# Gate-weight broadcast and expert-bias product in the second half, moved to three-part bf16 matmuls

A Trainium2 kernel in raw Bass, reviewed for correctness before it was run.

## The reference

~~~python
import numpy as np
import jax
import jax.numpy as jnp
def _softmax(x, axis=-1):
    return jax.nn.softmax(x, axis=axis)
def _gelu(x):
    return jax.nn.gelu(x, approximate=True)
def _silu(x):
    return jax.nn.silu(x)
def _sigmoid(x):
    return jax.nn.sigmoid(x)
def _layernorm(x, axis=-1, eps=1e-05):
    m = jnp.mean(x, axis=axis, keepdims=True)
    v = jnp.var(x, axis=axis, keepdims=True)
    return (x - m) / jnp.sqrt(v + eps)
def _scatter_add(tgt, idx, src, axis=0):
    return tgt.at[idx].add(src)
def _segment_sum(src, seg, n):
    return jax.ops.segment_sum(src, seg, n)
kernel_name = 'mk_gnn_ffn_d1_gnn_r8_a1a64c'
def setup_inputs(seed: int=0):
    np.random.seed(seed)
    _w = jnp.asarray
    def _rec_inputs():
        import jax
        import jax.numpy as jnp
        _gk = jax.random.key(seed)
        x = -0.0003713 + 1 * jax.random.normal(jax.random.fold_in(_gk, 1), (12500, 256), jnp.float32)
        _s = jax.random.randint(jax.random.fold_in(_gk, 2), (100000,), 0, 12500, jnp.int32)
        _d = jax.random.randint(jax.random.fold_in(_gk, 3), (100000,), 0, 12500, jnp.int32)
        _loop = jnp.arange(12500, dtype=jnp.int32)
        src = jnp.concatenate([_s, _d, _loop])
        dst = jnp.concatenate([_d, _s, _loop])
        _o = jnp.argsort(dst, stable=True)
        src = src[_o]
        dst = dst[_o]
        edge_attr_32 = 0.000189758 + 1.00013 * jax.random.normal(jax.random.fold_in(_gk, 11), (212500, 32), jnp.float32)
        return (x, src, dst, edge_attr_32)
    x, src, dst, edge_attr_32 = _rec_inputs()
    def _L0_gnn_setup():
        import jax, jax.numpy as jnp
        import numpy as np
        N_NODES = 6250
        N_EDGES = 200000
        IN_CH = 256
        ADAPTER = 64
        EDGE_DIM = 32
        key = jax.random.key(seed)
        ks = jax.random.split(key, 12)
        s = lambda k, shape: jax.random.normal(k, shape, dtype=jnp.float32) * 0.05
        x = jax.random.normal(ks[0], (N_NODES, IN_CH), dtype=jnp.float32)
        edge_index = jax.random.randint(ks[1], (2, N_EDGES), 0, N_NODES, dtype=jnp.int64)
        edge_attr = jax.random.normal(ks[2], (N_EDGES, EDGE_DIM), dtype=jnp.float32)
        return {'x': x, 'edge_index': edge_index, 'edge_attr': edge_attr, 'W_down': s(ks[3], (ADAPTER, IN_CH)), 'b_down': jnp.zeros((ADAPTER,), jnp.float32), 'W_time': s(ks[4], (ADAPTER, EDGE_DIM)), 'b_time': jnp.zeros((ADAPTER,), jnp.float32), 'W_fusion': s(ks[5], (ADAPTER, 2 * ADAPTER)), 'b_fusion': jnp.zeros((ADAPTER,), jnp.float32), 'W_up': s(ks[6], (IN_CH, ADAPTER)), 'b_up': jnp.zeros((IN_CH,), jnp.float32)}
    _L0_gnn_all = _L0_gnn_setup()
    _L0_gnn_in = {k: v for k, v in _L0_gnn_all.items() if k in ('W_down', 'b_down', 'W_time', 'b_time', 'W_fusion', 'b_fusion', 'W_up', 'b_up')}
    del _L0_gnn_all
    def _L0_ffn_setup():
        import jax, jax.numpy as jnp
        import numpy as np
        B, A = (512, 8)
        IN, OUT = (256, 256)
        SH1, SH2 = (256, 128)
        EH1, EH2 = (128, 64)
        E, TOPK = (4, 2)
        def _shared_mlp(x, W1, b1, W2, b2, W3, b3):
            h = jax.nn.relu(x @ W1 + b1)
            h = jax.nn.relu(h @ W2 + b2)
            return h @ W3 + b3
        def _experts_mlp(x, eW1, eb1, eW2, eb2, eW3, eb3):
            h = jax.nn.relu(jnp.einsum('baf,efh->ebah', x, eW1) + eb1[:, None, None, :])
            h = jax.nn.relu(jnp.einsum('ebah,ehg->ebag', h, eW2) + eb2[:, None, None, :])
            o = jnp.einsum('ebag,ego->ebao', h, eW3) + eb3[:, None, None, :]
            return jnp.moveaxis(o, 0, -1)
        key = jax.random.key(seed)
        ks = jax.random.split(key, 16)
        s = 0.05
        return {'x': jax.random.normal(ks[0], (B, A, IN), jnp.float32), 'sW1': jax.random.normal(ks[1], (IN, SH1), jnp.float32) * s, 'sb1': jnp.zeros((SH1,), jnp.float32), 'sW2': jax.random.normal(ks[2], (SH1, SH2), jnp.float32) * s, 'sb2': jnp.zeros((SH2,), jnp.float32), 'sW3': jax.random.normal(ks[3], (SH2, OUT), jnp.float32) * s, 'sb3': jnp.zeros((OUT,), jnp.float32), 'eW1': jax.random.normal(ks[4], (E, IN, EH1), jnp.float32) * s, 'eb1': jnp.zeros((E, EH1), jnp.float32), 'eW2': jax.random.normal(ks[5], (E, EH1, EH2), jnp.float32) * s, 'eb2': jnp.zeros((E, EH2), jnp.float32), 'eW3': jax.random.normal(ks[6], (E, EH2, OUT), jnp.float32) * s, 'eb3': jnp.zeros((E, OUT), jnp.float32), 'gW': jax.random.normal(ks[7], (IN, E), jnp.float32) * s, 'gb': jnp.zeros((E,), jnp.float32)}
    _L0_ffn_all = _L0_ffn_setup()
    _L0_ffn_in = {k: v for k, v in _L0_ffn_all.items() if k in ('sW1', 'sb1', 'sW2', 'sb2', 'sW3', 'sb3', 'eW1', 'eb1', 'eW2', 'eb2', 'eW3', 'eb3', 'gW', 'gb')}
    del _L0_ffn_all
    return {'x': x, 'src': src, 'dst': dst, 'edge_attr_32': edge_attr_32, 'L0_gnn_W_down': _L0_gnn_in['W_down'], 'L0_gnn_b_down': _L0_gnn_in['b_down'], 'L0_gnn_W_time': _L0_gnn_in['W_time'], 'L0_gnn_b_time': _L0_gnn_in['b_time'], 'L0_gnn_W_fusion': _L0_gnn_in['W_fusion'], 'L0_gnn_b_fusion': _L0_gnn_in['b_fusion'], 'L0_gnn_W_up': _L0_gnn_in['W_up'], 'L0_gnn_b_up': _L0_gnn_in['b_up'], 'L0_ffn_sW1': _L0_ffn_in['sW1'], 'L0_ffn_sb1': _L0_ffn_in['sb1'], 'L0_ffn_sW2': _L0_ffn_in['sW2'], 'L0_ffn_sb2': _L0_ffn_in['sb2'], 'L0_ffn_sW3': _L0_ffn_in['sW3'], 'L0_ffn_sb3': _L0_ffn_in['sb3'], 'L0_ffn_eW1': _L0_ffn_in['eW1'], 'L0_ffn_eb1': _L0_ffn_in['eb1'], 'L0_ffn_eW2': _L0_ffn_in['eW2'], 'L0_ffn_eb2': _L0_ffn_in['eb2'], 'L0_ffn_eW3': _L0_ffn_in['eW3'], 'L0_ffn_eb3': _L0_ffn_in['eb3'], 'L0_ffn_gW': _L0_ffn_in['gW'], 'L0_ffn_gb': _L0_ffn_in['gb']}
def reference(x, src, dst, edge_attr_32, L0_gnn_W_down, L0_gnn_b_down, L0_gnn_W_time, L0_gnn_b_time, L0_gnn_W_fusion, L0_gnn_b_fusion, L0_gnn_W_up, L0_gnn_b_up, L0_ffn_sW1, L0_ffn_sb1, L0_ffn_sW2, L0_ffn_sb2, L0_ffn_sW3, L0_ffn_sb3, L0_ffn_eW1, L0_ffn_eb1, L0_ffn_eW2, L0_ffn_eb2, L0_ffn_eW3, L0_ffn_eb3, L0_ffn_gW, L0_ffn_gb):
    import jax
    import jax.numpy as jnp
    def _L0_gnn_ref(x, edge_index, edge_attr, W_down, b_down, W_time, b_time, W_fusion, b_fusion, W_up, b_up):
        import jax, jax.numpy as jnp
        import numpy as np
        N_NODES = 6250
        N_EDGES = 200000
        IN_CH = 256
        ADAPTER = 64
        EDGE_DIM = 32
        n = x.shape[0]
        node_feat = jax.nn.relu(x @ W_down.T + b_down)
        time_feat = jax.nn.relu(edge_attr @ W_time.T + b_time)
        src = edge_index[0]
        sums = jax.ops.segment_sum(time_feat, src, num_segments=n)
        counts = jax.ops.segment_sum(jnp.ones((time_feat.shape[0],), jnp.float32), src, num_segments=n)
        node_time_feat = sums / jnp.maximum(counts, 1.0)[:, None]
        combined = jnp.concatenate([node_feat, node_time_feat], axis=-1)
        fused = jax.nn.relu(combined @ W_fusion.T + b_fusion)
        out = fused @ W_up.T + b_up
        return x + out
    def _L0_ffn_ref(x, sW1, sb1, sW2, sb2, sW3, sb3, eW1, eb1, eW2, eb2, eW3, eb3, gW, gb):
        import jax, jax.numpy as jnp
        import numpy as np
        B, A = (512, 8)
        IN, OUT = (256, 256)
        SH1, SH2 = (256, 128)
        EH1, EH2 = (128, 64)
        E, TOPK = (4, 2)
        def _shared_mlp(x, W1, b1, W2, b2, W3, b3):
            h = jax.nn.relu(x @ W1 + b1)
            h = jax.nn.relu(h @ W2 + b2)
            return h @ W3 + b3
        def _experts_mlp(x, eW1, eb1, eW2, eb2, eW3, eb3):
            h = jax.nn.relu(jnp.einsum('baf,efh->ebah', x, eW1) + eb1[:, None, None, :])
            h = jax.nn.relu(jnp.einsum('ebah,ehg->ebag', h, eW2) + eb2[:, None, None, :])
            o = jnp.einsum('ebag,ego->ebao', h, eW3) + eb3[:, None, None, :]
            return jnp.moveaxis(o, 0, -1)
        all_out = _experts_mlp(x, eW1, eb1, eW2, eb2, eW3, eb3)
        shared = _shared_mlp(x, sW1, sb1, sW2, sb2, sW3, sb3)
        gates = jax.nn.softmax(x @ gW + gb, axis=-1)
        topv, topi = jax.lax.top_k(gates, TOPK)
        topw = jax.nn.softmax(topv, axis=-1)
        sel = jnp.take_along_axis(all_out, topi[:, :, None, :], axis=-1)
        gated = jnp.sum(sel * topw[:, :, None, :], axis=-1)
        return shared + gated
    edge_index = jnp.stack([src, dst])
    x = x + _L0_gnn_ref(_layernorm(x, axis=-1), edge_index, edge_attr_32, L0_gnn_W_down, L0_gnn_b_down, L0_gnn_W_time, L0_gnn_b_time, L0_gnn_W_fusion, L0_gnn_b_fusion, L0_gnn_W_up, L0_gnn_b_up)
    x = x + _L0_ffn_ref(_layernorm(x, axis=-1)[None], L0_ffn_sW1, L0_ffn_sb1, L0_ffn_sW2, L0_ffn_sb2, L0_ffn_sW3, L0_ffn_sb3, L0_ffn_eW1, L0_ffn_eb1, L0_ffn_eW2, L0_ffn_eb2, L0_ffn_eW3, L0_ffn_eb3, L0_ffn_gW, L0_ffn_gb)[0]
    return x
_drawn_inputs = setup_inputs
def setup_inputs(seed=0):
    import zlib
    import numpy as np
    out = dict(_drawn_inputs(seed))
    spreads = {'L0_gnn_b_down': (0.0, 2.0),
     'L0_gnn_b_time': (0.0, 2.0),
     'L0_gnn_b_fusion': (0.0, 0.46),
     'L0_gnn_b_up': (0.0, 0.1),
     'L0_ffn_sb1': (0.0, 0.789),
     'L0_ffn_sb2': (0.0, 0.377),
     'L0_ffn_sb3': (0.0, 0.1),
     'L0_ffn_eb1': (0.0, 2.0),
     'L0_ffn_eb2': (0.0, 0.8),
     'L0_ffn_eb3': (0.0, 0.1),
     'L0_ffn_gb': (0.0, 0.708)}
    factors = {'edge_attr_32': 8.0, 'L0_gnn_W_time': 8.0}
    for name, (base, spread) in spreads.items():
        noise = np.random.default_rng([zlib.crc32(name.encode()), seed]).standard_normal(out[name].shape)
        drawn = base * np.exp(spread * noise) if base else spread * noise
        out[name] = jnp.asarray(drawn.astype(out[name].dtype))
    for name, factor in factors.items():
        out[name] = (out[name] * factor).astype(out[name].dtype)
    return out
~~~

## The kernel before

This version passed the check below.

Parts that the change does not touch are left out, as marked.

~~~python
from contextlib import ExitStack
import concourse.bass as bass
import numpy as np
from concourse import mybir
P = 128
class Steps:
    def __init__(self):
        self.value_of = {}
        self.counts = {}
        self.queues = {}
    def engine(self, name, own_sem):
        queue = []
        self.queues[name] = queue
        def do(emit, needs=(), mark=None, sem=None):
            at = own_sem if sem is None else sem
            by = 1 if sem is None else 16
            signalled = mark is not None
            if signalled:
                self.counts[at] = self.counts.get(at, 0) + by
                assert mark not in self.value_of, mark
                self.value_of[mark] = (at, self.counts[at])
            queue.append((needs, emit, at if signalled else None, by))
# ... lines 23 to 27 left out
                at, value = self.value_of[need]
                if seen.get(at, 0) < value:
                    engine.wait_ge(at, value)
                    seen[at] = value
            ins = emit(engine)
            if sem is not None:
                ins.then_inc(sem, by)
def weight_columns(d, a, ed, sh1, sh2, e, h1, h2, out):
    k = d // P
    return {
        "wd": (P, (k, a)), "wt": (ed + 1, (a,)), "wf_node": (a, (a,)), "wf_time": (a, (a,)), "wu": (a + 1, (d,)),
        "w1": (P, (k, sh1)), "w2": (P, (k, sh2)), "w3": (P, (out,)), "we1": (P, (e, k, h1)), "we2": (P, (e, h2)),
        "we3": (P, (e // 2, out)), "b3": (e + 1, (out,)), "wg": (P, (k, e)), "bg": (P, (e,)),
        "b_d": (a, (1,)), "b_f": (a, (1,)), "b_1": (P, (k,)), "b_2": (P, (1,)), "b_e1": (P, (e,)), "b_e2": (P, (e // 2,)),
    }
def gnn_ffn(nc, x, src_t, attr_t, weights, dims, out):
    f32, bf16, i32 = mybir.dt.float32, mybir.dt.bfloat16, mybir.dt.int32
    ALU, ACT, AX = mybir.AluOpType, mybir.ActivationFunctionType, mybir.AxisListType
    N, D = x.shape
    ET = src_t.shape[1]
    D, A, ED, SH1, SH2, E_, H1, H2, OUT = dims
    NT = -(-N // P)
    TG = 5
    EG = ET // TG
    assert TG * NT <= 512 and ET % TG == 0
    LG = 3
    NL = -(-EG // LG)
    R = 2
    CH = R * P
    SH = CH.bit_length() - 1
    CL = 8
    SHARES = (45, 35, 20)
    cuts = [0]
    for share in SHARES[:-1]:
        cuts.append(cuts[-1] + max(LG, EG * share // 100 // LG * LG))
    cuts.append(EG)
    parts = [(cuts[k], cuts[k + 1]) for k in range(len(SHARES))]
    part_of = [k for k, (g0, g1) in enumerate(parts) for _ in range(g0, g1)]
# ... lines 66 to 68 left out
    PT = max(g1 - g0 for g0, g1 in parts) * TG
    ONE, MID, LOW, LO, ROW = A, A + 1, 2 * A + 1, 3 * A + 1, 3 * A + 2
    SW = A + 1
    Z = 64
    TN = 4
    NG = -(-NT // TN)
    K = D // P
    assert (A, D, H1, H2, E_, SH1, SH2, OUT) == (64, 256, 128, 64, 4, 256, 128, 256)
    EPS = 1e-5
    nt = [min(TN, NT - TN * g) for g in range(NG)]
    rows = [[min(P, N - (TN * g + t) * P) for t in range(nt[g])] for g in range(NG)]
    tables = [nc.dram_tensor(f"table{k}", (n * CH, ROW), bf16, kind="Internal").ap() for k, n in enumerate(n_ch)]
    fused_dram = nc.dram_tensor("fused_node", (NG * A, TN * P), f32, kind="Internal").ap()
    x_ln = nc.dram_tensor("x_ln", (NG * P, TN * D), f32, kind="Internal").ap()
    with ExitStack() as ctx:
        def sb(name, shape, dt):
            return ctx.enter_context(nc.sbuf_tensor(name, shape, dt))
        def sem(name):
            return ctx.enter_context(nc.semaphore(name))
        s_pe, s_dve, s_act, s_pool = sem("s_pe"), sem("s_dve"), sem("s_act"), sem("s_pool")
        s_w, s_src, s_zero_tail, s_zero_ends = sem("s_w"), sem("s_src"), sem("s_zero_tail"), sem("s_zero_ends")
        NA, NP, NTB = 3, 6, 3
        s_attr = [sem(f"s_attr{i}") for i in range(NA)]
        s_scatter = [sem(f"s_scatter{i}") for i in range(NP)]
        s_fused = [sem(f"s_fused{i}") for i in range(2)]
        s_fused_in = [sem(f"s_fused_in{i}") for i in range(2)]
# ... lines 95 to 98 left out
        s_out = [sem(f"s_out{i}") for i in range(2)]
        w_all = sb("w_all", list(weights.shape), f32)
        views, at = {}, 0
        for name, (used, shape) in weight_columns(*dims).items():
            free = int(np.prod(shape))
            v = w_all[0:used, at:at + free]
            at += free
            if len(shape) > 1:
                names = "abc"[:len(shape)]
                v = v.rearrange(f"p ({' '.join(names)}) -> p {' '.join(names)}", **dict(zip(names[1:], shape[1:])))
            views[name] = v
        wd, wf_node, wf_time = views["wd"], views["wf_node"], views["wf_time"]
        wt = views["wt"]
        wu = views["wu"]
        w1, w2, w3, wg, bg = views["w1"], views["w2"], views["w3"], views["wg"], views["bg"]
        we1, we2 = views["we1"], views["we2"]
        we3 = views["we3"]
        b3 = views["b3"]
        b_d, b_f, b_1, b_2 = views["b_d"], views["b_f"], views["b_1"], views["b_2"]
        b_e1, b_e2 = views["b_e1"], views["b_e2"]
        iota_row = sb("iota_row", [P, P], f32)
        iota_col = sb("iota_col", [P, 1], f32)
        iota_bf = sb("iota_bf", [P, P], bf16)
        iota_wide = sb("iota_wide", [P, P, CL * R], bf16)
        ident = sb("ident", [P, P], f32)
        before = sb("before", [P, P], bf16)
        notbefore = sb("notbefore", [P, P], bf16)
        ones_bf = sb("ones_bf", [P, P], bf16)
        ones = sb("ones", [P, P], f32)
        eps_col = sb("eps_col", [P, 1], f32)
        first_rank = sb("first_rank", [P, E_], f32)
        sums_all = sb("sums", [P, max(NT * SW, Z * ROW // 2)], f32)
        sums = sums_all[:, 0:NT * SW]
        offs = sb("offs", [1, sum(n_ch)], i32)
        ARENA = 39000
        arena = sb("arena", [P, ARENA], f32)
        top = [0]
        def carve(shape, dt, partitions=P):
            free = int(np.prod(shape))
            words = free if dt != bf16 else (free + 1) // 2
            a = arena[0:partitions, top[0]:top[0] + words]
            top[0] += words
            assert top[0] <= ARENA, top[0]
            if dt != f32:
                a = a.bitcast(dt)[:, 0:free]
            if len(shape) == 1:
                return a
            names = "abcd"[:len(shape)]
            return a.rearrange(f"p ({' '.join(names)}) -> p {' '.join(names)}",
                               **dict(zip(names[1:], shape[1:])))
        src_i = carve([ET], i32)
        hi = carve([ET], bf16)
        lo = carve([ET], bf16)
        thr = carve([NT], f32)
        ge_count = carve([NT + 1], f32)
        tot = carve([NT + 1], f32)
        n_i = carve([NT], i32)
        c_i = carve([NT], i32)
        n_chunks = carve([NT], f32)
        end_chunk = carve([NT], f32)
        first_chunk = carve([NT], f32)
        last_chunk = carve([NT], f32)
        zeros_row = carve([NT], f32)
# ... lines 162 to 166 left out
        attr = [carve([LG * TG * P], f32, ED + 1) for _ in range(NA)]
        pay = [carve([TG, ROW], bf16) for _ in range(NP)]
        pos = [carve([TG], i32) for _ in range(NP)]
        onehot = [carve([TG, NT], bf16) for _ in range(2)]
        picked = carve([TG, NT], f32)
# ... lines 172 to 211 left out
        h1 = carve([K, TN * P], f32)
        h2 = carve([TN * P], f32)
        e1 = carve([E_, TN * P], f32)
        e2r = carve([2, TN * P], f32)
        e2 = carve([2, TN * P], f32)
        lg = carve([TN, E_], f32)
        gm = carve([TN], f32)
        ge = carve([TN, E_], f32)
        sel1 = carve([TN, E_], f32)
        sel2 = carve([TN, E_], f32)
        sc = carve([TN, E_], f32)
        m1 = carve([TN], f32)
        m2 = carve([TN], f32)
        mt = carve([TN], f32)
        wa = carve([TN], f32)
        wb = carve([TN], f32)
        w5 = carve([TN, E_ + 1], f32)
        w_wide = carve([TN, E_ // 2, 2 * H2], f32)
        w5_t = carve([TN * P], f32, E_ + 1)
        o = [carve([TN, D], f32) for _ in range(2)]
        assert max(used_1, top[0]) <= ARENA, (used_1, top[0])
        bank = [ctx.enter_context(nc.psum_tensor(f"bank{i}", [P, 512], f32)) for i in range(8)]
        steps = Steps()
        sp = steps.engine("sp", None)
        pe = steps.engine("pe", s_pe)
        dve = steps.engine("dve", s_dve)
        act = steps.engine("act", s_act)
        pool = steps.engine("pool", s_pool)
        def b3d(a, n, m):
            return a.unsqueeze(2).to_broadcast([a.shape[0], n, m])
        def b3r(a, n, m):
            return a.unsqueeze(1).to_broadcast([a.shape[0], n, m])
        sp(lambda e: e.dma_start(src_i, src_t), mark="src", sem=s_src)
        sp(lambda e: e.dma_start(w_all[:], weights), mark="weights", sem=s_w)
        def load_attr(n):
            first, m = n * LG, min(LG, EG - n * LG)
            needs = [("feat", (n - NA) * LG + LG - 1)] if n >= NA else ["attr_ones"]
            sp(lambda e: e.dma_start(attr[n % NA][0:ED, 0:m * TG * P],
                                     attr_t[:, first * TG * P:(first + m) * TG * P]),
               needs, ("attr", n), s_attr[n % NA])
        dve(lambda e: e.memset(sums_all[:], 0.0), mark="zeros")
        for a in attr:
            dve(lambda e, a=a: e.memset(a[ED:ED + 1, :], 1.0), mark=("attr_ones_", id(a)))
        dve(lambda e: e.memset(ones_bf[:], 1.0), mark="attr_ones")
        dve(lambda e: e.memset(ones[:], 1.0))
        dve(lambda e: e.memset(eps_col[:], EPS))
# ... lines 258 to 260 left out
        for q in pay:
            dve(lambda e, q=q: e.memset(q[:, :, ONE:ONE + 1], 1.0))
        pool(lambda e: e.iota(iota_row[:], pattern=[[1, P]], base=0, channel_multiplier=0,
                              allow_small_or_imprecise_dtypes=True))
        pool(lambda e: e.iota(iota_bf[:], pattern=[[1, P]], base=0, channel_multiplier=0,
                              allow_small_or_imprecise_dtypes=True))
        pool(lambda e: e.iota(iota_col[:], pattern=[[0, 1]], base=0, channel_multiplier=1,
                              allow_small_or_imprecise_dtypes=True))
        pool(lambda e: e.iota(first_rank[:], pattern=[[-1, E_]], base=E_, channel_multiplier=0,
                              allow_small_or_imprecise_dtypes=True))
        pool(lambda e: e.iota(iota_chunk, pattern=[[1, max(n_ch)]], base=0, channel_multiplier=0,
                              allow_small_or_imprecise_dtypes=True), mark="iota")
        dve(lambda e: e.tensor_scalar(thr, iota_row[:, 0:NT], -1.0, 0.5, ALU.mult, ALU.add), ["iota"], "thr")
# ... lines 274 to 409 left out
        BEHIND = max(lag for lag, _ in edge_stages)
        def node_first(a):
# ... lines 412 to 428 left out
            def normed():
                dve(lambda e: e.reciprocal(rs_a[:, 0:n], sd_a[:, 0:n]), [("sd_a", a)], ("rs_a", a))
                for t in range(n):
                    dve(lambda e, t=t: e.tensor_scalar(xn_a[:, t, :], xg[:, t, :], mv_a[:, t, 0:1], rs_a[:, t:t + 1], ALU.subtract, ALU.mult),
                        [("rs_a", a)] + ([("xt_ps", a - 1), ("xs_a", a - 1)] if a else []), ("xn_a", a) if t == n - 1 else None)
                dve(lambda e: e.tensor_tensor(xs_a[:, 0:n, :], xg[:, 0:n, :], xn_a[:, 0:n, :], ALU.add),
                    [("xn_a", a)] + ([("x_ln", a - 1)] if a else []), ("xs_a", a))
                sp(lambda e: e.dma_start(x_ln[a * P:(a + 1) * P, 0:n * D], xs_a[:, 0:n, :].rearrange("p t d -> p (t d)")),
                   [("xs_a", a)], ("x_ln", a), s_xln[a % 2])
            def transposes():
                for k in range(K):
                    for t in range(n):
                        pe(lambda e, k=k, t=t: e.transpose(bank[3 + k][:, t * P:(t + 1) * P], xn_a[:, t, k * P:(k + 1) * P], ident[:]),
                           [("xn_a", a)] + ([("xt_a", a - 1)] if a else []), ("xt_ps", a) if (k, t) == (K - 1, n - 1) else None)
            def evacuate():
                for k in range(K):
                    act(lambda e, k=k: e.activation(xt_a[:, k, 0:w], bank[3 + k][:, 0:w], ACT.Copy),
                        [("xt_ps", a)], ("xt_a", a) if k == K - 1 else None)
            def down():
                for k in range(K):
                    pe(lambda e, k=k: e.matmul(bank[5][0:A, 0:w], wd[:, k, :], xt_a[:, k, 0:w], start=k == 0, stop=k == K - 1),
                       [("xt_a", a)] + ([("fused_a", a - 1)] if a else []), ("down", a) if k == K - 1 else None)
            def down_relu():
                act(lambda e: e.activation(nf_a[:, 0:w], bank[5][0:A, 0:w], ACT.Relu, bias=b_d), [("down", a)], ("nf_a", a))
            def fuse():
                pe(lambda e: e.matmul(bank[5][0:A, 0:w], wf_node, nf_a[:, 0:w], start=True, stop=True), [("nf_a", a)], ("fuse", a))
            def keep():
                act(lambda e: e.activation(fused_a[a % 2][:, 0:w], bank[5][0:A, 0:w], ACT.Identity, bias=b_f),
                    [("fuse", a)] + ([("fused_kept", a - 2)] if a >= 2 else []), ("fused_a", a))
            def store():
                sp(lambda e: e.dma_start(fused_dram[a * A:(a + 1) * A, 0:w], fused_a[a % 2][:, 0:w]), [("fused_a", a)], ("fused_kept", a), s_fused[a % 2])
            return [load, lambda: None, stats, root, normed, transposes, evacuate, down, down_relu, fuse, keep, store]
        period = max(EG // (NG + 1), 1)
        at_group = {}
        for a in range(NG):
            for k, step in enumerate(node_first(a)):
                at_group.setdefault(a * max(period, 11) + k, []).append(step)
        room = max(1, parts[0][1] - 2 * NP - 4)
        per = -(-(NT - 1) * (len(parts) - 1) // room)
        at = NP
        for k in range(1, len(parts)):
            for c in range(1, NT, per):
                at_group.setdefault(at, []).append(lambda k=k, c=c: [sign_count(k, x_) for x_ in range(c, min(c + per, NT))])
                at += 1
            at_group.setdefault(at, []).append(lambda k=k: sizes(k, NT))
        all_zeroed = [("ends", len(parts) - 1)]
        regs = []
        hots = [0]
        def sum_steps(k):
            t0 = sum(loads[:k])
            banks = [6, 7] if k < len(parts) - 1 else [3, 4, 5, 6, 7]
            done = [("scattered", g) for g in range(max(0, parts[k][1] - NP), parts[k][1])]
            def load(n):
                t = t0 + n
                sp(lambda e: e.dma_start(tab[t % NTB], tables[k][n * CL * CH:(n + 1) * CL * CH, :].rearrange("(c p r) w -> p c r w", p=P, r=R)),
                   ([("sum_ps", t - NTB)] if t >= NTB else []) + (done if n == 0 else []), ("tab", t), s_table[t % NTB])
            def make_hot(n):
                t = t0 + n
                two = t % 2
# ... lines 488 to 490 left out
            def ps_of(n, c):
                h = 2 * n + c // 4
                return bank[banks[h % len(banks)]][:, (c % 4) * SW:(c % 4 + 1) * SW], banks[h % len(banks)]
            def add_up(n):
                t = t0 + n
                for c in range(CL):
                    ps, b = ps_of(n, c)
                    needs = [("hot", t)] + (last_read[b] if c % 4 == 0 else [])
                    for i, (r, c0, w) in enumerate([(r, c0, w) for r in range(R) for c0, w in ((0, SW), (MID, A), (LOW, A))]):
                        pe(lambda e, c=c, ps=ps, i=i, r=r, c0=c0, w=w: e.matmul(ps[:, 0:w], hot[t % 2][:, :, c * R + r], tab[t % NTB][:, c, r, c0:c0 + w],
                                                                                start=i == 0, stop=i == 3 * R - 1),
                           needs, (("sum_ps", t) if c == CL - 1 else ("sum_ps4", t)) if (c % 4, i) == (3, 3 * R - 1) else None)
# ... lines 503 to 537 left out
        for k in range(len(parts) - 1):
            g0, g1 = parts[k + 1]
            start = g0 + BEHIND + NP + 2
            turns = sum_turns(k)
            stop = g1 + BEHIND
            for i, (dve_half, pe_half) in enumerate(turns):
                g = start + i * (stop - start) // len(turns)
                first_in_group.setdefault(g, []).append(dve_half)
                last_in_group.setdefault(g, []).append(pe_half)
        for g in range(max(EG + BEHIND, max(at_group) + 1)):
            for step in first_in_group.get(g, []):
                step()
# ... lines 550 to 552 left out
            if g % LG == 0 and g and g // LG + NA - 1 < NL:
                load_attr(g // LG + NA - 1)
            for step in at_group.get(g, []) + last_in_group.get(g, []):
                step()
        for b in (3, 4, 5):
            last_read[b] = [("fused_a", NG - 1), ("xt_a", NG - 1)]
        for dve_half, pe_half in sum_turns(len(parts) - 1):
            dve_half()
            pe_half()
        last = sum(loads) - 1
        dve(lambda e: e.tensor_tensor(sums, sums, sums_odd, ALU.add), [("added", last, CL - 1), ("added", last, CL - 2)], "summed")
        summed = "summed"
        first_half_done = [(name, a) for a in range(max(0, NG - 2), NG) for name in ("x_ln", "fused_kept")]
        BX, BO, BH, BS, BG = (0, 1), (2, 3), (4, 5), 6, 7
        dve(lambda e: e.memset(minus_half, -0.5), [summed], "minus_half")
        dve(lambda e: e.memset(w5[:, :, E_:E_ + 1], 1.0))
        dve(lambda e: e.memset(fused[A:A + 1, :], 1.0), mark="fused_one")
        def half(i, t):
            return bank[i[t // 2]][:, (t % 2) * D:(t % 2 + 1) * D]
        def prev(name, g, back=1):
            return [(name, g - back)] if g >= back else []
        def load_xs(g):
            sp(lambda e: e.dma_start(xs[g % 2][:, 0:nt[g], :].rearrange("p t d -> p (t d)"), x_ln[g * P:(g + 1) * P, 0:nt[g] * D]),
               [summed] + first_half_done + prev("x1", g, 2), ("xs", g), s_xln_in[g % 2])
            sp(lambda e: e.dma_start(fused_in[g % 2][:, 0:nt[g] * P], fused_dram[g * A:(g + 1) * A, 0:nt[g] * P]),
               prev("pre", g, 2), ("fused_in", g), s_fused_in[g % 2])
        def light_mean(g):
            n = nt[g]
            s3 = sums[:, g * TN * SW:(g * TN + n) * SW].rearrange("p (t c) -> p t c", c=SW)
            dve(lambda e: e.tensor_scalar(cnt[:, 0:n], s3[:, :, A], 1.0, None, ALU.max), [summed], ("cnt", g))
            dve(lambda e: e.reciprocal(rcnt[:, 0:n], cnt[:, 0:n]), [("cnt", g)], ("rcnt", g))
            dve(lambda e: e.tensor_tensor(ntf[:, 0:n, :], s3[:, :, 0:A], b3d(rcnt[:, 0:n], n, A), ALU.mult),
                [("rcnt", g)] + prev("ntf_ps", g), ("ntf", g))
        def light_mean_t(g):
            n = nt[g]
            for t in range(n):
                pe(lambda e, t=t: e.transpose(bank[BS][0:A, t * P:(t + 1) * P], ntf[:, t, :], ident[:]),
                   [("ntf", g)] + prev("logits", g), ("ntf_ps", g) if t == n - 1 else None)
            act(lambda e: e.activation(ntf_t[:, 0:n * P], bank[BS][0:A, 0:n * P], ACT.Copy), [("ntf_ps", g)], ("ntf_t", g))
        def light_fuse(g):
            w = nt[g] * P
            pe(lambda e: e.matmul(bank[BS][0:A, 0:w], wf_time, ntf_t[:, 0:w], start=True, stop=True), [("ntf_t", g)], ("fuse_ps", g))
            dve(lambda e: e.tensor_tensor(pre[:, 0:w], bank[BS][0:A, 0:w], fused_in[g % 2][:, 0:w], ALU.add),
                [("fuse_ps", g), ("fused_in", g)] + prev("fused", g), ("pre", g))
            act(lambda e: e.activation(fused[0:A, 0:w], pre[:, 0:w], ACT.Relu), [("pre", g)], ("fused", g))
        def light_up(g):
            n = nt[g]
            xq = x1[g % 2]
            for t in range(n):
                pe(lambda e, t=t: e.matmul(half(BX, t), fused[:, t * P:(t + 1) * P], wu, start=True, stop=True),
                   [("fused", g), "fused_one"] + prev("yt", g), ("up", g) if t == n - 1 else None)
            for t in range(0, n, 2):
                m = min(2, n - t)
                dve(lambda e, t=t, m=m: e.tensor_tensor(xq[:, t:t + m, :].rearrange("p t d -> p (t d)"), xs[g % 2][:, t:t + m, :].rearrange("p t d -> p (t d)"),
                                                        bank[BX[t // 2]][:, 0:m * D], ALU.add),
                    [("up", g), ("xs", g)] + prev("o", g, 2), ("x1", g) if t + 2 >= n else ("x1a", g))
            for t in range(n):
                dve(lambda e, t=t: e.bn_stats(stat[:, t, :], xq[:, t, :]), [("x1", g)], ("stat", g, t))
# ... lines 611 to 625 left out
        def light_gate(g):
            n = nt[g]
            gp = bank[BS][:, 0:n * E_]
            for t in range(n):
                at = gp[:, t * E_:(t + 1) * E_]
                for k in range(K):
                    pe(lambda e, k=k, t=t, at=at: e.matmul(at, yt[:, k, t * P:(t + 1) * P], wg[:, k, :], start=k == 0, stop=k == K - 1),
                       [("yt", g), ("pre", g)], ("gate_ps", g) if (t, k) == (n - 1, K - 1) else None)
            g3 = gp.rearrange("p (t c) -> p t c", c=E_)
            dve(lambda e: e.tensor_tensor(sc[:, 0:n, :], g3, b3r(bg, n, E_), ALU.add), [("gate_ps", g)], ("logits", g))
            dve(lambda e: e.tensor_reduce(gm[:, 0:n], sc[:, 0:n, :], AX.X, ALU.max), [("logits", g)], ("gm", g))
            dve(lambda e: e.tensor_tensor(lg[:, 0:n, :], sc[:, 0:n, :], b3d(gm[:, 0:n], n, E_), ALU.subtract), [("gm", g)], ("lg", g))
            act(lambda e: e.activation(ge[:, 0:n, :], lg[:, 0:n, :], ACT.Exp), [("lg", g)], ("ge", g))
        def light_top2(g):
            n = nt[g]
            last = [("ge", g)]
            at = [0]
            def link(emit):
                at[0] += 1
                dve(emit, [last[0]], ("top", g, at[0]))
                last[0] = ("top", g, at[0])
            v = lambda a: a[:, 0:n, :]
            c = lambda a: b3d(a[:, 0:n], n, E_)
            link(lambda e: e.tensor_reduce(m1[:, 0:n], v(ge), AX.X, ALU.add))
            link(lambda e: e.reciprocal(m2[:, 0:n], m1[:, 0:n]))
            link(lambda e: e.tensor_tensor(v(ge), v(ge), c(m2), ALU.mult))
            def pick(m, sel):
                link(lambda e: e.tensor_reduce(m[:, 0:n], v(ge), AX.X, ALU.max))
                link(lambda e: e.tensor_tensor(v(sc), v(ge), c(m), ALU.is_equal))
                link(lambda e: e.tensor_tensor(v(sc), v(sc), b3r(first_rank[:], n, E_), ALU.mult))
                link(lambda e: e.tensor_reduce(mt[:, 0:n], v(sc), AX.X, ALU.max))
                link(lambda e: e.tensor_tensor(v(sel), v(sc), c(mt), ALU.is_equal))
            pick(m1, sel1)
            link(lambda e: e.scalar_tensor_tensor(v(ge), v(sel1), -2.0, v(ge), ALU.mult, ALU.add))
            pick(m2, sel2)
            link(lambda e: e.tensor_tensor(mt[:, 0:n], m2[:, 0:n], m1[:, 0:n], ALU.subtract))
            act(lambda e: e.activation(wb[:, 0:n], mt[:, 0:n], ACT.Exp), [last[0]], ("e2", g))
            last[0] = ("e2", g)
            link(lambda e: e.tensor_scalar(mt[:, 0:n], wb[:, 0:n], 1.0, None, ALU.add))
            link(lambda e: e.reciprocal(wa[:, 0:n], mt[:, 0:n]))
            link(lambda e: e.tensor_tensor(wb[:, 0:n], wb[:, 0:n], wa[:, 0:n], ALU.mult))
            link(lambda e: e.tensor_tensor(v(sel1), v(sel1), c(wa), ALU.mult))
            link(lambda e: e.tensor_tensor(v(sel2), v(sel2), c(wb), ALU.mult))
            dve(lambda e: e.tensor_tensor(w5[:, 0:n, 0:E_], v(sel1), v(sel2), ALU.add), [last[0]], ("w5", g))
            for t in range(n):
                pool(lambda e, t=t: e.tensor_copy(w_wide[:, t, :, :].rearrange("p q (e j) -> p (q e) j", j=H2), b3d(w5[:, t, 0:E_], E_, H2)),
                     [("w5", g)] + prev("spread1", g), ("w_wide", g) if t == n - 1 else None)
        uses = [0]
        def hidden(g, name, out_sb, parts, bias, needs):
            w = nt[g] * P
            u = uses[0]
            uses[0] += 1
            b = bank[BH[u % 2]]
            for i, (po, pn, lhs, rhs, first, final) in enumerate(parts):
                pe(lambda e, po=po, pn=pn, lhs=lhs, rhs=rhs, first=first, final=final: e.matmul(b[po:po + pn, 0:w], lhs, rhs, start=first, stop=final),
                   needs + ([("hid", u - 2)] if u >= 2 else []), ("hid_ps", u) if i == len(parts) - 1 else None)
            act(lambda e: e.activation(out_sb, b[:, 0:w], ACT.Relu, bias=bias), [("hid_ps", u)], ("hid", u))
            steps.value_of[(name, g)] = steps.value_of[("hid", u)]
        def shared1(g, m):
            w = nt[g] * P
            hidden(g, f"h1_{m}", h1[:, m, 0:w], [(0, P, w1[:, k, m * P:(m + 1) * P], yt[:, k, 0:w], k == 0, k == K - 1) for k in range(K)],
                   b_1[:, m:m + 1], [("yt", g)])
        def shared2(g):
            w = nt[g] * P
            hidden(g, "h2", h2[:, 0:w], [(0, P, w2[:, k, :], h1[:, k, 0:w], k == 0, k == K - 1) for k in range(K)], b_2, [("h1_0", g), ("h1_1", g)])
        def expert1(g, x_):
            w = nt[g] * P
            hidden(g, f"e1_{x_}", e1[:, x_, 0:w], [(0, P, we1[:, x_, k, :], yt[:, k, 0:w], k == 0, k == K - 1) for k in range(K)],
                   b_e1[:, x_:x_ + 1], [("yt", g)])
        def expert2(g, q):
            w = nt[g] * P
            hidden(g, f"e2_{q}", e2r[:, q, 0:w], [(i * H2, H2, we2[:, 2 * q + i, :], e1[:, 2 * q + i, 0:w], True, True) for i in range(2)],
                   b_e2[:, q:q + 1], [(f"e1_{2 * q}", g), (f"e1_{2 * q + 1}", g)])
        def weights_t(g):
            n = nt[g]
            for t in range(n):
                pe(lambda e, t=t: e.transpose(bank[BG][0:E_ + 1, t * P:(t + 1) * P], w5[:, t, :], ident[:]),
                   [("w5", g)], ("w5_ps", g) if t == n - 1 else None)
            act(lambda e: e.activation(w5_t[:, 0:n * P], bank[BG][0:E_ + 1, 0:n * P], ACT.Copy), [("w5_ps", g)], ("w5_t", g))
        def spread(g, q):
            n = nt[g]
            for t in range(n):
                pe(lambda e, t=t: e.transpose(bank[BG][:, t * P:(t + 1) * P], w_wide[:, t, q, :], ident[:]),
                   [("w5_t", g) if q == 0 else ("mul0", g), ("w_wide", g)], (f"spread{q}", g) if t == n - 1 else None)
            dve(lambda e: e.tensor_tensor(e2[:, q, 0:n * P], e2r[:, q, 0:n * P], bank[BG][:, 0:n * P], ALU.mult),
                [(f"spread{q}", g), (f"e2_{q}", g)] + prev("out_ps", g), (f"mul{q}", g))
        def final(g, part):
            n = nt[g]
            if part == 0:
                terms = [(h2, w3, ("h2", g)), (w5_t, b3, ("w5_t", g)), (e2[:, 0, :], we3[:, 0, :], ("mul0", g))]
            else:
                terms = [(e2[:, 1, :], we3[:, 1, :], ("mul1", g))]
            for i, (lhs, rhs, need) in enumerate(terms):
                for t in range(n):
                    pe(lambda e, t=t, i=i, lhs=lhs, rhs=rhs: e.matmul(half(BO, t), lhs[:, t * P:(t + 1) * P], rhs, start=part == 0 and i == 0 and t % 2 == 0,
                                                                      stop=part == 1, skip_group_check=True),
                       [need] + (prev("o", g) if part == 0 else []), ("out_ps", g) if (part, t) == (1, n - 1) else None)
        def finish(g):
            n = nt[g]
            for t in range(0, n, 2):
                m = min(2, n - t)
                dve(lambda e, t=t, m=m: e.tensor_tensor(o[g % 2][:, t:t + m, :].rearrange("p t d -> p (t d)"), x1[g % 2][:, t:t + m, :].rearrange("p t d -> p (t d)"),
                                                        bank[BO[t // 2]][:, 0:m * D], ALU.add),
                    [("out_ps", g)] + prev("stored", g, 2), ("o", g) if t + 2 >= n else None)
            full = sum(r == P for r in rows[g])
            r0 = g * TN * P
            if full:
                sp(lambda e: e.dma_start(out[r0:r0 + full * P, :].rearrange("(t p) d -> p t d", p=P), o[g % 2][:, 0:full, :]),
                   [("o", g)], ("stored_full", g), s_out[g % 2])
            if full < n:
                sp(lambda e: e.dma_start(out[r0 + full * P:N, :], o[g % 2][0:rows[g][-1], full, :]), [("o", g)], ("stored_part", g), s_out[g % 2])
            steps.value_of[("stored", g)] = steps.value_of[("stored_part" if full < n else "stored_full", g)]
        load_xs(0)
        light_mean(0)
        for i in range(NG + 1):
            heavy, light = i - 1 if i else None, i if i < NG else None
            after = i + 1 if i + 1 < NG else None
            both = [
                (heavy, lambda g: shared1(g, 0)), (heavy, lambda g: shared1(g, 1)), (light, light_mean_t),
                (heavy, lambda g: expert1(g, 0)), (light, light_fuse), (heavy, lambda g: expert1(g, 1)),
                (heavy, shared2), (light, light_up), (heavy, weights_t), (heavy, lambda g: expert2(g, 0)),
                (heavy, lambda g: expert1(g, 2)), (heavy, lambda g: spread(g, 0)), (heavy, lambda g: expert1(g, 3)),
                (heavy, lambda g: final(g, 0)), (light, light_y_t), (heavy, lambda g: expert2(g, 1)),
                (heavy, lambda g: spread(g, 1)), (after, light_mean), (light, light_gate), (heavy, lambda g: final(g, 1)),
                (light, light_top2), (heavy, finish),
            ]
            if i + 1 < NG:
                load_xs(i + 1)
            for g, step in both:
                if g is not None:
                    step(g)
        def wait_outputs(e):
            for g in range(max(0, NG - 2), NG):
                at, value = steps.value_of[("stored", g)]
                e.wait_ge(at, value)
        with nc.Block() as block:
# ... lines 762 to 766 left out
            def _(e):
                steps.emit("pe", e)
            @block.vector
            def _(e):
                steps.emit("dve", e)
            @block.scalar
            def _(e):
                steps.emit("act", e)
            @block.gpsimd
            def _(e):
                steps.emit("pool", e)
def kernel(**inputs):
    import concourse.bacc as bacc
    from concourse.bass_utils import run_bass_kernel_spmd
    a = {k: np.asarray(v) for k, v in inputs.items()}
    n, d = a["x"].shape
    edges, ed = a["edge_attr_32"].shape
    node_tiles = -(-n // P)
    tg = 5
    tiles = -(-edges // (P * tg)) * tg
    assert n < node_tiles * P
    src = np.full((tiles * P,), node_tiles * P - 1, np.int32)
    src[:edges] = a["src"]
    attr = np.zeros((ed, tiles * P), np.float32)
    attr[:, :edges] = a["edge_attr_32"].T
    g, f = "L0_gnn_", "L0_ffn_"
    def by_partition(w):
        return w.reshape(-1, P, w.shape[-1]).transpose(1, 0, 2)
    ew1, ew2, ew3 = a[f + "eW1"], a[f + "eW2"], a[f + "eW3"]
    e, _, h1 = ew1.shape
    h2 = ew2.shape[2]
    parts = {
        "wd": by_partition(a[g + "W_down"].T), "wt": np.vstack([a[g + "W_time"].T, a[g + "b_time"][None]]),
        "wf_node": a[g + "W_fusion"].T[:len(a[g + "b_down"])], "wf_time": a[g + "W_fusion"].T[len(a[g + "b_down"]):],
        "wu": np.vstack([a[g + "W_up"].T, a[g + "b_up"][None]]),
        "w1": by_partition(a[f + "sW1"]), "w2": by_partition(a[f + "sW2"]), "w3": a[f + "sW3"],
        "we1": ew1.reshape(e, -1, P, h1).transpose(2, 0, 1, 3), "we2": ew2.transpose(1, 0, 2),
        "we3": ew3.reshape(e // 2, 2 * h2, -1).transpose(1, 0, 2), "b3": np.vstack([a[f + "eb3"], a[f + "sb3"][None]]),
        "wg": by_partition(a[f + "gW"]), "bg": np.broadcast_to(a[f + "gb"], (P, e)),
        "b_d": a[g + "b_down"][:, None], "b_f": a[g + "b_fusion"][:, None],
        "b_1": a[f + "sb1"].reshape(-1, P).T, "b_2": a[f + "sb2"][:, None],
        "b_e1": a[f + "eb1"].T, "b_e2": a[f + "eb2"].reshape(e // 2, -1).T,
    }
    dims = (d, len(a[g + "b_down"]), ed, a[f + "sW1"].shape[1], a[f + "sW2"].shape[1], e, h1, h2, ew3.shape[2])
    columns = weight_columns(*dims)
    weights = np.zeros((P, sum(int(np.prod(shape)) for _, shape in columns.values())), np.float32)
    at = 0
    for name, (used, shape) in columns.items():
        free = int(np.prod(shape))
        weights[:used, at:at + free] = parts[name].reshape(used, free)
        at += free
    given = [("x", a["x"]), ("src_t", src.reshape(tiles, P).T), ("attr_t", attr), ("weights", weights)]
    nc = bacc.Bacc("TRN2", target_bir_lowering=False, num_devices=1)
    arrays, args = {}, []
    for name, v in given:
        v = np.ascontiguousarray(v)
        arrays[f"in_{name}"] = v
        args.append(nc.dram_tensor(f"in_{name}", v.shape, mybir.dt.from_np(v.dtype), kind="ExternalInput").ap())
    args.append(nc.dram_tensor("out_rows", (n, d), mybir.dt.float32, kind="ExternalOutput").ap())
# ... lines 826 to 828 left out
~~~

## The change

The gate weights used to be widened to 128 columns on the Pool engine and transposed tile by tile to reach expert-hidden layout. This version splits each weight into three exact bf16 parts, arranges them with the bias ones in 45 columns, and transposes once per tile. For each `q`, a single bf16 matmul against a 0/1 `spread` matrix then broadcasts the weights for a whole group. The same 45 rows, multiplied by a three-part bf16 split of the output biases, give the bias term at near-fp32 accuracy without fp32 matmul cost. `expert1(g, 2)` is issued before `weights_t` to cover the gate chain.

~~~diff
--- before.py
+++ after.py
@@ -36,9 +36,9 @@
     k = d // P
     return {
         "wd": (P, (k, a)), "wt": (ed + 1, (a,)), "wf_node": (a, (a,)), "wf_time": (a, (a,)), "wu": (a + 1, (d,)),
         "w1": (P, (k, sh1)), "w2": (P, (k, sh2)), "w3": (P, (out,)), "we1": (P, (e, k, h1)), "we2": (P, (e, h2)),
-        "we3": (P, (e // 2, out)), "b3": (e + 1, (out,)), "wg": (P, (k, e)), "bg": (P, (e,)),
+        "we3": (P, (e // 2, out)), "b3": (9 * (e + 1), (out,)), "b3_part": (9 * (e + 1), (3,)), "spread": (9 * (e + 1), (e // 2, P)), "wg": (P, (k, e)), "bg": (P, (e,)),
         "b_d": (a, (1,)), "b_f": (a, (1,)), "b_1": (P, (k,)), "b_2": (P, (1,)), "b_e1": (P, (e,)), "b_e2": (P, (e // 2,)),
     }
 def gnn_ffn(nc, x, src_t, attr_t, weights, dims, out):
     f32, bf16, i32 = mybir.dt.float32, mybir.dt.bfloat16, mybir.dt.int32
@@ -112,11 +112,14 @@
         wu = views["wu"]
         w1, w2, w3, wg, bg = views["w1"], views["w2"], views["w3"], views["wg"], views["bg"]
         we1, we2 = views["we1"], views["we2"]
         we3 = views["we3"]
-        b3 = views["b3"]
+        b3, b3_part = views["b3"], views["b3_part"]
+        S = 9 * (E_ + 1)
         b_d, b_f, b_1, b_2 = views["b_d"], views["b_f"], views["b_1"], views["b_2"]
         b_e1, b_e2 = views["b_e1"], views["b_e2"]
+        b3_bf = sb("b3_bf", [S, OUT], bf16)
+        spread_bf = sb("spread_bf", [S, E_ // 2, P], bf16)
         iota_row = sb("iota_row", [P, P], f32)
         iota_col = sb("iota_col", [P, 1], f32)
         iota_bf = sb("iota_bf", [P, P], bf16)
         iota_wide = sb("iota_wide", [P, P, CL * R], bf16)
@@ -145,8 +148,13 @@
                 return a
             names = "abcd"[:len(shape)]
             return a.rearrange(f"p ({' '.join(names)}) -> p {' '.join(names)}",
                                **dict(zip(names[1:], shape[1:])))
+        b3_high = carve([OUT], bf16, S)
+        b3_mid = carve([OUT], bf16, S)
+        b3_rest = carve([OUT], f32, S)
+        b3_low = carve([OUT], f32, S)
+        b3_sum = carve([OUT], f32, S)
         src_i = carve([ET], i32)
         hi = carve([ET], bf16)
         lo = carve([ET], bf16)
         thr = carve([NT], f32)
@@ -224,11 +232,14 @@
         m2 = carve([TN], f32)
         mt = carve([TN], f32)
         wa = carve([TN], f32)
         wb = carve([TN], f32)
-        w5 = carve([TN, E_ + 1], f32)
-        w_wide = carve([TN, E_ // 2, 2 * H2], f32)
-        w5_t = carve([TN * P], f32, E_ + 1)
+        w4 = carve([TN, E_], f32)
+        w4_high = carve([TN, E_], bf16)
+        w4_rest = carve([TN, E_], f32)
+        w4_mid = carve([TN, E_], bf16)
+        w5 = carve([TN, 3, 3, E_ + 1], f32)
+        w5_t = carve([TN * P], bf16, S)
         o = [carve([TN, D], f32) for _ in range(2)]
         assert max(used_1, top[0]) <= ARENA, (used_1, top[0])
         bank = [ctx.enter_context(nc.psum_tensor(f"bank{i}", [P, 512], f32)) for i in range(8)]
         steps = Steps()
@@ -471,8 +482,18 @@
                 at_group.setdefault(at, []).append(lambda k=k, c=c: [sign_count(k, x_) for x_ in range(c, min(c + per, NT))])
                 at += 1
             at_group.setdefault(at, []).append(lambda k=k: sizes(k, NT))
         all_zeroed = [("ends", len(parts) - 1)]
+        def split_b3():
+            dve(lambda e: e.tensor_copy(spread_bf[:], views["spread"]), ["weights"])
+            dve(lambda e: e.tensor_copy(b3_high, b3), (), "b3_high")
+            dve(lambda e: e.tensor_tensor(b3_rest, b3, b3_high, ALU.subtract), ["b3_high"], "b3_rest")
+            dve(lambda e: e.tensor_copy(b3_mid, b3_rest), ["b3_rest"], "b3_mid")
+            dve(lambda e: e.tensor_tensor(b3_low, b3_rest, b3_mid, ALU.subtract), ["b3_mid"], "b3_low")
+            dve(lambda e: e.tensor_scalar(b3_sum, b3_high, b3_part[:, 0:1], None, ALU.mult), ["b3_high"], "b3_sum1")
+            dve(lambda e: e.scalar_tensor_tensor(b3_sum, b3_mid, b3_part[:, 1:2], b3_sum, ALU.mult, ALU.add), ["b3_sum1", "b3_mid"], "b3_sum2")
+            dve(lambda e: e.scalar_tensor_tensor(b3_bf[:], b3_low, b3_part[:, 2:3], b3_sum, ALU.mult, ALU.add), ["b3_sum2", "b3_low"], "b3_bf")
+        at_group.setdefault(NP, []).append(split_b3)
         regs = []
         hots = [0]
         def sum_steps(k):
             t0 = sum(loads[:k])
@@ -564,9 +585,10 @@
         summed = "summed"
         first_half_done = [(name, a) for a in range(max(0, NG - 2), NG) for name in ("x_ln", "fused_kept")]
         BX, BO, BH, BS, BG = (0, 1), (2, 3), (4, 5), 6, 7
         dve(lambda e: e.memset(minus_half, -0.5), [summed], "minus_half")
-        dve(lambda e: e.memset(w5[:, :, E_:E_ + 1], 1.0))
+        dve(lambda e: e.memset(w5, 0.0), mark="w5_zero")
+        dve(lambda e: e.memset(w5[:, :, 0, :, E_:E_ + 1], 1.0), ["w5_zero"], "w5_one")
         dve(lambda e: e.memset(fused[A:A + 1, :], 1.0), mark="fused_one")
         def half(i, t):
             return bank[i[t // 2]][:, (t % 2) * D:(t % 2 + 1) * D]
         def prev(name, g, back=1):
@@ -665,12 +687,18 @@
             link(lambda e: e.reciprocal(wa[:, 0:n], mt[:, 0:n]))
             link(lambda e: e.tensor_tensor(wb[:, 0:n], wb[:, 0:n], wa[:, 0:n], ALU.mult))
             link(lambda e: e.tensor_tensor(v(sel1), v(sel1), c(wa), ALU.mult))
             link(lambda e: e.tensor_tensor(v(sel2), v(sel2), c(wb), ALU.mult))
-            dve(lambda e: e.tensor_tensor(w5[:, 0:n, 0:E_], v(sel1), v(sel2), ALU.add), [last[0]], ("w5", g))
+            link(lambda e: e.tensor_tensor(v(w4), v(sel1), v(sel2), ALU.add))
+            link(lambda e: e.tensor_copy(v(w4_high), v(w4)))
+            link(lambda e: e.tensor_tensor(v(w4_rest), v(w4), v(w4_high), ALU.subtract))
+            link(lambda e: e.tensor_copy(v(w4_mid), v(w4_rest)))
             for t in range(n):
-                pool(lambda e, t=t: e.tensor_copy(w_wide[:, t, :, :].rearrange("p q (e j) -> p (q e) j", j=H2), b3d(w5[:, t, 0:E_], E_, H2)),
-                     [("w5", g)] + prev("spread1", g), ("w_wide", g) if t == n - 1 else None)
+                three = lambda a, t=t: a[:, t:t + 1, :].to_broadcast([P, 3, E_])
+                dve(lambda e, t=t, three=three: e.tensor_copy(w5[:, t, 0, :, 0:E_], three(w4_high)), [last[0]] + prev("w5_ps", g))
+                dve(lambda e, t=t, three=three: e.tensor_copy(w5[:, t, 1, :, 0:E_], three(w4_mid)))
+                dve(lambda e, t=t, three=three: e.tensor_tensor(w5[:, t, 2, :, 0:E_], three(w4_rest), three(w4_mid), ALU.subtract),
+                    (), ("w5", g) if t == n - 1 else None)
         uses = [0]
         def hidden(g, name, out_sb, parts, bias, needs):
             w = nt[g] * P
             u = uses[0]
@@ -698,22 +726,21 @@
                    b_e2[:, q:q + 1], [(f"e1_{2 * q}", g), (f"e1_{2 * q + 1}", g)])
         def weights_t(g):
             n = nt[g]
             for t in range(n):
-                pe(lambda e, t=t: e.transpose(bank[BG][0:E_ + 1, t * P:(t + 1) * P], w5[:, t, :], ident[:]),
+                pe(lambda e, t=t: e.transpose(bank[BG][0:S, t * P:(t + 1) * P], w5[:, t, :, :, :].rearrange("p i j e -> p (i j e)"), ident[:]),
                    [("w5", g)], ("w5_ps", g) if t == n - 1 else None)
-            act(lambda e: e.activation(w5_t[:, 0:n * P], bank[BG][0:E_ + 1, 0:n * P], ACT.Copy), [("w5_ps", g)], ("w5_t", g))
+            act(lambda e: e.activation(w5_t[:, 0:n * P], bank[BG][0:S, 0:n * P], ACT.Copy), [("w5_ps", g)], ("w5_t", g))
         def spread(g, q):
             n = nt[g]
-            for t in range(n):
-                pe(lambda e, t=t: e.transpose(bank[BG][:, t * P:(t + 1) * P], w_wide[:, t, q, :], ident[:]),
-                   [("w5_t", g) if q == 0 else ("mul0", g), ("w_wide", g)], (f"spread{q}", g) if t == n - 1 else None)
+            pe(lambda e: e.matmul(bank[BG][:, 0:n * P], spread_bf[:, q, :], w5_t[:, 0:n * P], start=True, stop=True),
+               [("w5_t", g) if q == 0 else ("mul0", g)], (f"spread{q}", g))
             dve(lambda e: e.tensor_tensor(e2[:, q, 0:n * P], e2r[:, q, 0:n * P], bank[BG][:, 0:n * P], ALU.mult),
                 [(f"spread{q}", g), (f"e2_{q}", g)] + prev("out_ps", g), (f"mul{q}", g))
         def final(g, part):
             n = nt[g]
             if part == 0:
-                terms = [(h2, w3, ("h2", g)), (w5_t, b3, ("w5_t", g)), (e2[:, 0, :], we3[:, 0, :], ("mul0", g))]
+                terms = [(h2, w3, ("h2", g)), (w5_t, b3_bf[:], ("w5_t", g)), (e2[:, 0, :], we3[:, 0, :], ("mul0", g))]
             else:
                 terms = [(e2[:, 1, :], we3[:, 1, :], ("mul1", g))]
             for i, (lhs, rhs, need) in enumerate(terms):
                 for t in range(n):
@@ -742,10 +769,10 @@
             after = i + 1 if i + 1 < NG else None
             both = [
                 (heavy, lambda g: shared1(g, 0)), (heavy, lambda g: shared1(g, 1)), (light, light_mean_t),
                 (heavy, lambda g: expert1(g, 0)), (light, light_fuse), (heavy, lambda g: expert1(g, 1)),
-                (heavy, shared2), (light, light_up), (heavy, weights_t), (heavy, lambda g: expert2(g, 0)),
-                (heavy, lambda g: expert1(g, 2)), (heavy, lambda g: spread(g, 0)), (heavy, lambda g: expert1(g, 3)),
+                (heavy, shared2), (light, light_up), (heavy, lambda g: expert1(g, 2)),
+                (heavy, weights_t), (heavy, lambda g: expert2(g, 0)), (heavy, lambda g: spread(g, 0)), (heavy, lambda g: expert1(g, 3)),
                 (heavy, lambda g: final(g, 0)), (light, light_y_t), (heavy, lambda g: expert2(g, 1)),
                 (heavy, lambda g: spread(g, 1)), (after, light_mean), (light, light_gate), (heavy, lambda g: final(g, 1)),
                 (light, light_top2), (heavy, finish),
             ]
@@ -794,15 +821,19 @@
         return w.reshape(-1, P, w.shape[-1]).transpose(1, 0, 2)
     ew1, ew2, ew3 = a[f + "eW1"], a[f + "eW2"], a[f + "eW3"]
     e, _, h1 = ew1.shape
     h2 = ew2.shape[2]
+    row = np.arange(9 * (e + 1))
+    part_j, expert = row // (e + 1) % 3, row % (e + 1)
+    b3_part = part_j[:, None] == np.arange(3)
+    spread = (part_j == 0)[:, None, None] & (expert[:, None, None] == (np.arange(e // 2)[:, None] * 2 + np.arange(P) // h2))
     parts = {
         "wd": by_partition(a[g + "W_down"].T), "wt": np.vstack([a[g + "W_time"].T, a[g + "b_time"][None]]),
         "wf_node": a[g + "W_fusion"].T[:len(a[g + "b_down"])], "wf_time": a[g + "W_fusion"].T[len(a[g + "b_down"]):],
         "wu": np.vstack([a[g + "W_up"].T, a[g + "b_up"][None]]),
         "w1": by_partition(a[f + "sW1"]), "w2": by_partition(a[f + "sW2"]), "w3": a[f + "sW3"],
         "we1": ew1.reshape(e, -1, P, h1).transpose(2, 0, 1, 3), "we2": ew2.transpose(1, 0, 2),
-        "we3": ew3.reshape(e // 2, 2 * h2, -1).transpose(1, 0, 2), "b3": np.vstack([a[f + "eb3"], a[f + "sb3"][None]]),
+        "we3": ew3.reshape(e // 2, 2 * h2, -1).transpose(1, 0, 2), "b3": np.tile(np.vstack([a[f + "eb3"], a[f + "sb3"][None]]), (9, 1)), "b3_part": b3_part, "spread": spread,
         "wg": by_partition(a[f + "gW"]), "bg": np.broadcast_to(a[f + "gb"], (P, e)),
         "b_d": a[g + "b_down"][:, None], "b_f": a[g + "b_fusion"][:, None],
         "b_1": a[f + "sb1"].reshape(-1, P).T, "b_2": a[f + "sb2"][:, None],
         "b_e1": a[f + "eb1"].T, "b_e2": a[f + "eb2"].reshape(e // 2, -1).T,
~~~

## The check

The check is the build for the chip, then a run in the instruction-level simulator with its race detector on. The run must end, and the outputs must be finite and agree with the reference within bounds. The ways it can end:

A. it passes
B. a data race: two accesses to the same memory (SBUF, PSUM or DRAM) that nothing orders, a PSUM bank conflict among them
C. a semaphore race: a wait that different increments can meet, or an increment or clear that is not ordered with a wait and can change what the wait sees
D. deadlock or hang: instructions wait on each other for ever, whether the build finds the cycle, the simulator stops, or the run times out
E. NaN or inf turns up in an output or on the way
F. wrong values: finite, but they differ from the reference by more than the check allows
G. a read of memory that was never written or still holds another tile's data, or an access out of bounds
H. the build refuses the kernel: no space, an operand or instruction that the hardware rules do not allow, or a check of the builder such as low-precision accumulation
I. the chip stops the program with an error

## The review, before the run

**Layout and values.** `w5` is `[TN, 3, 3, E_+1]`, so after the transpose the row is `(i*3+j)*5+e`, 45 rows in all.
- The host uses `row // (e + 1) % 3` for j and `row % (e + 1)` for the expert, which matches.
- `spread` is 1 only for j = 0 and `expert == 2q + p//64`. PSUM partition p therefore receives high+mid+low of the right expert, in the order `expert2` fills `e2r`.
- Expert index 4 never matches, so the bias ones do not leak into the broadcast.
- The ones sit at `w5[:, :, 0, :, E_:E_+1]`, that is i = 0 and every j. They pick up `sb3` high, mid and low once each. The i = 1, 2 entries of that column stay zero from the memset.
- Three 8-bit parts cover the 24-bit fp32 significand, so the bf16 writes of `w5_t` and `b3_bf` lose nothing that matters.

**Bias split.** `split_b3` waits for `weights` on its first instruction. Each later read of a DVE result names its mark or one set after it, and the in-place `b3_sum` update waits on `b3_sum1`. The unmarked `spread_bf` copy precedes every `("w5", g)` mark on the same engine, and PE reaches it through `w5`, `w5_ps` and `w5_t`.

**`w5`.**
- The zero memset is waited on by the ones memset, so later copies are ordered behind it.
- Copies for t = 0 wait on `last[0]`, the `w4_mid` copy, and on `prev("w5_ps", g)`. The previous transposes have therefore finished reading.
- The later unwaited copies follow on DVE, and `("w5", g)` is set on the last one.

**`w5_t`.** ACT overwrites it after `("w5_ps", g)`. Its readers, `spread(g-1, q)` and `final(g-1, 0)`, come earlier in the PE queue, so they have completed.

**Bank 7.**
- The transposes fill rows 0:45 and ACT reads exactly those rows.
- `spread` 0 waits for `w5_t`, and `spread` 1 waits for `mul0`.
- The next transposes wait for `("w5", g)`, which follows `mul1` of g-1 in the DVE queue.
- The spread output is 4*128 = 512 fp32, exactly one bank.

**Banks 2 and 3.** The bf16 bias matmul joins fp32 matmuls in one accumulation. Both write fp32 PSUM, and the start flags are unchanged. As the PSUM page of the Trainium skill describes, the first start clears the whole bank's bits, so the odd tile's first write overwrites.

**Reordering.** `weights_t` still precedes `expert2(g, 0)`. That preserves the chain protecting `e2r`: PE waits on `w5(g)`, which follows `mul1(g-1)`. `expert1(g, 2)` follows `expert2(g-1, 1)` on PE, and the rotating banks keep their `("hid", u - 2)` wait. Every need names an earlier-listed step, so no cycle appears.

**Marks.** All new marks are unique. Nothing visible still refers to `w_wide`.

**Shapes.** The host arrays reshape to (45, 256), (45, 3) and (45, 256). All new DVE operands start at partition 0. The full `w5` memset has four free dimensions, but they are contiguous.

**Space.** The visible SBUF tensors come to about 209.4 KB: arena 156000, sums 25480, weights 15720, `offs` about 4.5 KB, the rest small. The SBUF page gives about 208 KiB (212992 bytes) usable, so this fits with a few KB spare.

**Least trust.** The five new carves before `src_i` add 128+128+256+256+256 = 1024 words to the first half, with `ARENA` still 39000. Visible and inferred first-half buffers (attr 5760, pay 2910, `tab` about 4656, `hot` about 2048, `sums_odd` about 6370, node tiles about 6–7 thousand) put the total in the thirties of thousands. The margin cannot be settled from the shown lines.

The same shift changes which first-half buffer lies under `w5`, `ntf` and `fused`. DVE writes these after `summed` alone, without `first_half_done`. A clash would need the last `xs_a` or `fused_a` store to fall there. Their second-half offsets, up to about 15 thousand, make that unlikely.

Chances: A 80%, B 4%, C 1%, D 2%, E 1%, F 3%, G 1%, H 7%, I 1%.

Forecast: A

## The result

The version passed the check.

## Which parts matter

Each of these was run through the same check:

- the change without its part at lines 475 to 568 (from `regs = []`) of the kernel before: was refused by the build ("IndexError: slice (Some(4), Some(5), None) for dimension 2 is out of range [0, 3] for [128, 4, 3, 3, 5] /   line 785, in gnn_ffn: @block.vector /   line 787, in _: steps.emit("dve", e)")

## Why

The version passed, so the assertions on `ARENA` held, nothing deadlocked and the outputs stayed within bounds. The printed lines explain most of this.

**Zeros and ones in `w5`.** Row `(i*3+j)*5+e` of the transposed `w5` carries part i of the weight for expert e. It is multiplied by part j of that expert's bias.
- The per-tile copies write only `0:E_`, so column 4 gets its values from the two memsets alone.
- `dve(lambda e: e.memset(w5, 0.0), mark="w5_zero")` supplies i = 1 and 2. The second memset waits on `"w5_zero"` and sets i = 0 to one, so `sb3` is added once.
- Without the zero fill, those six rows would hold whatever the arena held there, times `sb3` (not run).

The one partial run kept the old `w5[:, :, E_:E_ + 1]` against the new shape. The build refused it: "slice (Some(4), Some(5), None) for dimension 2 is out of range [0, 3] for [128, 4, 3, 3, 5]". It shows that the memset had to change with the shape. The run also left out `split_b3`, and it says nothing about whether that or the zeros are needed.

**The numbers.** `w4_high` and `w4_mid` are bf16, and the third part is `w4_rest` minus `w4_mid`. Three 8-bit parts cover a 24-bit significand. The transpose runs on fp32 `w5`, and the ACT copy into bf16 `w5_t` then finds values that already fit. `b3_part` selects one bias part per row in the same way. Leaving out both the mid and low parts would bring bf16 error into gate weights and biases (not run).

**Where the split results live.** `b3_bf` and `spread_bf` are `sb(...)` tensors, while `b3_high` to `b3_sum` are carved from the arena. Only the two `sb` tensors are read in the second half. The line `assert max(used_1, top[0]) <= ARENA` suggests that the halves share the arena. A carved `b3_bf` could then have been overwritten before `final` read it (not run).

**Order from DVE to PE.** The mark `"b3_bf"` is never waited on, and the `spread_bf` copy has no mark. Both stand in the DVE queue before any `("w5", g)`. The transposes in `weights_t` wait for `("w5", g)`. `spread` and `final` follow them on PE, and `spread(g, 0)` and the bias product in `final(g, 0)` also name `("w5_t", g)`.

**Reuse of `w5`.** The copies name `prev("w5_ps", g)`. DVE has by then passed `mul1` of g-1, which waits for `("spread1", g - 1)`, a later PE mark than `("w5_ps", g - 1)`. By the printed test on `seen`, the new need probably emits no further wait.

**Bank 7 and `e2r`.** In each loop trip that has a heavy group g, `final(g, 1)` waits for `("mul1", g)` on PE before the trip ends. The next trip's transposes into bank 7 and its `expert2` matmuls stand later in that queue. ACT refills `e2r` only after those `expert2` matmuls. Within a group, `spread(g, 0)` waits for `("w5_t", g)` and `spread(g, 1)` for `("mul0", g)`. The second need is already covered: `final(g, 0)` stands earlier on PE, and its third term waits for `("mul0", g)`.

**Space.** The five new carves add 128 + 128 + 3·256 = 1024 words to the first half. The second half drops 20 + 1024 + 512 = 1556 words and adds 16 + 8 + 16 + 8 + 180 + 256 = 484.

**Not settled.** The margin below 39000 words rests on carves that are left out above. So does the first-half buffer that lies under `w5`, which DVE clears after `summed` without naming `first_half_done`. The pass shows no conflict in this layout and no more.

## On a chip

No chip run or timing is shown, so whether the new broadcast pays off there is open. The PSUM page of the Trainium skill states that matmuls write fp32 to PSUM and how its written-bits behave, which supports mixing the bf16 bias product with fp32 products in banks 2 and 3. It reports no measurement of such a mixed group.

## The review in hindsight

The forecast was right. The steps that decided it were the row formula `(i*3+j)*5+e` checked against the host arrays, the two ordered memsets of `w5`, and the DVE queue order that carries the unmarked `spread_bf` copy to PE.

One argument is right but names a second cover and not the first. The review says "`weights_t` still precedes `expert2(g, 0)`. That preserves the chain protecting `e2r`". That chain does hold, but it is not needed. `final(g, 1)` already carries `(e2[:, 1, :], we3[:, 1, :], ("mul1", g))`, so PE has waited for `mul1` of the previous group before any step of the next trip. The same line protects bank 7, where the review again relies on `("w5", g)`. A reader of the review could take the order of these two steps to be binding for `e2r`.

The arena was rightly named as the place of least trust. The lines that would settle it are left out.

## What to carry to other kernels

When a tile gains dimensions, search for every old index into it. The one partial run here failed at build because a memset still sliced dimension 2 of the new shape. When an operand is spread over more rows than the loop writes, list the entries that no loop instruction writes and find the line that fills them. When steps are reordered, find the first wait on the same engine that already covers the reuse before treating a position in the list as binding.
